# Two normalized residual convolutions, 3x3 and then 5x5, on half images

A Trainium2 kernel in raw Bass, and a series of changes to it. Each change is traced through the code, then its result is given.

Each image is handled as two halves, and the conv5 of a half runs `LAG` = 3 steps behind its conv3. The sync queue loads row bands into six `x_bands` slots and residual rows into two `x_own` slots, and, with the pool for half 1, moves conv3 results from `mid` into three `mid_bands` slots. The vector and scalar engines take statistics, normalize the bands and split them into high and low parts. The tensor engine accumulates the products of weight parts and band parts in PSUM banks 0 to 3 for conv3 and 4 to 7 for conv5, and its code is a set of branch-linked blocks. Every ordering between engines is an explicit semaphore count.

## The inputs

The reference program's inputs, by name, type and shape:

~~~text
x: float32 [16, 32, 128, 128]
L0_conv_weight: float32 [32, 32, 3, 3]
L0_conv_threshold: float32 [1]
L1_conv_kernel: float32 [32, 32, 5, 5]
L1_conv_bias: float32 [32]
~~~

## The kernel

This version passes the check below. Parts that the changes do not touch are left out, as marked.

~~~python
from contextlib import ExitStack
import concourse.bass as bass
import concourse.mybir as mybir
F32 = mybir.dt.float32
F16 = mybir.dt.float16
U32 = mybir.dt.uint32
ALU = mybir.AluOpType
ACT = mybir.ActivationFunctionType
AX = mybir.AxisListType
C = 32
Q = 4
P = Q * C
K3, K5 = 3, 5
GROUP = 2
EPS = 1e-5
BANKS = 4
LAG = 3
ALONE = 8
MEMBERS = Q * GROUP
T3, T5 = K3 * K3, K5 * K5
X3_BANK, X5_BANK = 0, 4
X_SLOTS, MID_SLOTS = 2, 5
XB_SLOTS, MB_SLOTS = 6, 3
SPARE = 4
PIECES = 2
PIX = 2.0 ** 7
WTOP = 2.0 ** 14
def two_blocks(nc, x, w3_dram, thr_dram, w5_dram, bias_dram, mix_dram, out):
    N, _, H, W = x.shape
    HALVES = 2 * N
    STEPS = HALVES + LAG
    PITCH = W + 4
    A = H // (2 * Q * Q)
    R3, R5 = A * Q + K3 - 1, A * Q + K5 - 1
    with ExitStack() as ctx:
        def sbuf(name, shape, dt=F32):
            return ctx.enter_context(nc.sbuf_tensor(name, shape, dt))
        def sem(name):
            return ctx.enter_context(nc.semaphore(name))
        mv_dram = nc.dram_tensor("mv_scratch", (N, P, 2, 2), F32, kind="Internal").ap()
# ... lines 41 to 90 left out
        psum = ctx.enter_context(nc.psum_tensor("psum", [P, 8, A * W], F32))
# ... lines 92 to 105 left out
        x_own_in = [sem(f"x_own_in{n}") for n in range(X_SLOTS)]
        out_stored = [sem(f"out_stored{n}") for n in range(MID_SLOTS)]
        x3_hi_go = sem("x3_hi_go")
        x3_lo_go = sem("x3_lo_go")
        bank3_go = sem("bank3_go")
        x5_hi_go = sem("x5_hi_go")
        x5_lo_go = sem("x5_lo_go")
        w3_go = sem("w3_go")
        apart_go = sem("apart_go")
        c3_whole = sem("c3_whole")
        a5_whole = sem("a5_whole")
        high3_whole = sem("high3_whole")
        b5_whole = sem("b5_whole")
        members_mixed = sem("members_mixed")
        mv_ready = sem("mv_ready")
        mv_out = sem("mv_out")
        mv_in = sem("mv_in")
        mix_loaded = sem("mix_loaded")
        mid1_moved = sem("mid1_moved")
# ... lines 125 to 146 left out
        def has3(s):
            return 0 <= s < HALVES
        def has5(s):
            return LAG <= s < HALVES + LAG
        def exchanged(s):
            if s == 2:
                return [("x", 2)]
            if not (LAG <= s < HALVES and s % 2):
                return []
            return [("mid", s // 2)] + ([("x", (s + 3) // 2)] if (s + 3) // 2 < N else [])
        EXCHANGES = [s for s in range(HALVES) if exchanged(s)]
        def exchange_number(s):
            return EXCHANGES.index(s) + 1
        LATE = HALVES - LAG - 1
        HALF_BANKS = BANKS // 2
        LAST = HALVES - 1
        LAST_GROUPS = (slice(HALF_BANKS, BANKS), slice(0, HALF_BANKS))
        def added_before(k, b):
            return BANKS * min(k, LATE) + HALF_BANKS * max(k - LATE, 0) + b
        def column(kind):
            return slice(0, 1) if kind == "x" else slice(1, 2)
        ROOTS = [("x", 0), ("x", 1), ("mid", 0)] + [stat for t in range(HALVES) for stat in exchanged(t)]
        MOVES = Q * Q + 2
        ON_SCALAR = range(1, LAG + 1)
        CLEARED = 4 + XB_SLOTS + 2 * MB_SLOTS
        def quad(q):
            return slice(q * C, (q + 1) * C)
        def own_rows(image, r, j):
            return image.rearrange("c (r i m j) w -> r j c (i m) w", r=2, i=BANKS, j=Q)[r, j]
        def as_rows(t, j, slot, banks=slice(0, BANKS)):
            return t[quad(j), slot, banks, :].rearrange("p i (m w) -> p (i m) w", w=W)
        def band(r, i, halo):
            first = A * Q * (BANKS * r + i) - halo
            return max(first, 0), min(first + A * Q + 2 * halo, H), max(-first, 0)
        def pad_rows(r, halo):
            return (0, slice(0, halo)) if r == 0 else (Q - 1, slice(A * Q + halo, A * Q + 2 * halo))
        def piece(h, i, j):
            first = A * i - (1 if j >= 2 and i else 0)
            last = A * (i + 1) + (1 if j < 2 and i + 1 < BANKS else 0)
            top = 2 + j + A * (first - A * i)
            return (mid_bands[quad(i), h % MB_SLOTS, top:top + A * (last - first - 1) + 1:A, :],
                    as_rows(mid, j, h % MID_SLOTS)[:, first:last, :])
        block = ctx.enter_context(nc.Block())
        @block.sync
        def _(sp):
            def load_own(h):
                for j in range(Q):
                    sp.dma_start(as_rows(x_own, j, h % X_SLOTS), own_rows(x[h // 2], h % 2, j),
                                 ).then_inc(x_own_in[h % X_SLOTS], 16)
            def store_out(k, banks, quads=range(Q)):
                for j in quads:
                    sp.dma_start(own_rows(out[k // 2], k % 2, j)[:, A * banks.start:A * banks.stop, :],
                                 as_rows(mid, j, k % MID_SLOTS, banks)).then_inc(out_stored[k % MID_SLOTS], 16)
            def load_bands(h):
                for i in range(Q):
                    y0, y1, at = band(h % 2, i, 1)
                    sp.dma_start(x_bands[quad(i), h % XB_SLOTS, at:at + y1 - y0, :], x[h // 2][:, y0:y1, :],
                                 ).then_inc(x_bands_in[h % XB_SLOTS], 16)
            def move_mid(h):
                sp.wait_ge(mid_made, PIECES * (h + 1))
                for i in range(Q):
                    for j in range(Q):
                        to, rows = piece(h, i, j)
                        sp.dma_start(to, rows).then_inc(mid_bands_in[h % MB_SLOTS], 16)
            def move_edges(n, source, to):
                sp.wait_ge(mid_made, PIECES * (2 * n + source + 1))
                for e in range(2):
                    if source < to:
                        sp.dma_start(mid_bands[quad(0), (2 * n + 1) % MB_SLOTS, e, :],
                                     mid[quad(2 + e), 2 * n % MID_SLOTS, BANKS - 1, (A - 1) * W:A * W],
                                     ).then_inc(mid_bands_in[(2 * n + 1) % MB_SLOTS], 16)
                    else:
                        sp.dma_start(mid_bands[quad(Q - 1), 2 * n % MB_SLOTS, 2 + A * Q + e, :],
                                     mid[quad(e), (2 * n + 1) % MID_SLOTS, 0, 0:W],
                                     ).then_inc(mid_bands_in[2 * n % MB_SLOTS], 16)
            for q in range(Q // 2):
                sp.dma_start(w3[quad(q), :, :], w3_dram.rearrange("i a b o -> i (a b) o")).then_inc(w3_loaded, 16)
            load_bands(0)
            load_bands(1)
            for q in range(Q):
                sp.dma_start(w5[quad(q), :, :], w5_dram.rearrange("i a b o -> i (a b) o")).then_inc(w_loaded, 16)
            load_bands(2)
            load_bands(3)
            load_own(0)
            load_own(1)
            sp.wait_ge(mid_made, PIECES)
            load_own(2)
            move_mid(0)
            move_edges(0, 1, 0)
            load_bands(4)
            load_own(3)
            move_edges(0, 0, 1)
            load_bands(5)
            move_mid(2)
            load_bands(6)
            load_bands(7)
            sp.wait_ge(a5_whole, 1)
            load_own(LAG + 1)
            move_edges(1, 1, 0)
            move_edges(1, 0, 1)
            move_mid(LAG)
            load_own(LAG + 2)
            load_bands(8)
            for s in range(LAG + 1, STEPS + 1):
                if has5(s - 1):
                    k = s - 1 - LAG
                    if k < LATE:
                        sp.wait_ge(out_added, BANKS * (k + 1))
                        store_out(k, slice(0, BANKS))
                    elif k == LAST:
                        for g, banks in enumerate(LAST_GROUPS):
                            sp.wait_ge(last_out, g + 1)
                            store_out(k, banks, range(Q // 2))
                    else:
                        sp.wait_ge(late_added, k - LATE + 1)
                        store_out(k, slice(HALF_BANKS, BANKS))
                        sp.wait_ge(out_added, added_before(k, HALF_BANKS))
                        store_out(k, slice(0, HALF_BANKS))
                if has3(s + XB_SLOTS - 1):
                    sp.wait_ge(norm1, s + 1)
                    load_bands(s + XB_SLOTS - 1)
                if has3(s):
# ... lines 269 to 274 left out
            for n in range(MID_SLOTS):
                sp.wait_ge(out_stored[n], 16 * Q * sum(1 if k < LATE else 2 for k in range(n, HALVES, MID_SLOTS)))
        @block.gpsimd
        def _(pool):
            for t in (x3_hi, x3_lo, x5_hi, x5_lo):
                nc.gpsimd.memset(t[:, :, 0:2], 0.0)
                nc.gpsimd.memset(t[:, :, PITCH - 2:PITCH], 0.0).then_inc(zeroed, 1)
            cleared = 4
            for n in range(XB_SLOTS):
                pool.wait_ge(zeroed, cleared)
                q, at = pad_rows(n % 2, 1)
                nc.gpsimd.memset(x_bands[quad(q), n, at, :], 0.0).then_inc(zeroed, 1)
                cleared += 1
            for n in range(MB_SLOTS):
                for r in range(2):
                    pool.wait_ge(zeroed, cleared)
                    q, at = pad_rows(r, 2)
                    nc.gpsimd.memset(mid_bands[quad(q), n, at, :], 0.0).then_inc(zeroed, 1)
                    cleared += 1
            pool.wait_ge(zeroed, CLEARED)
            pool.wait_ge(w5_bounded, 1)
            nc.gpsimd.tensor_scalar(w5[:, :, :], w5[:, :, :], wfac[:, 1:2], None, ALU.mult).then_inc(w5_scaled, 1)
            pool.wait_ge(w5_hi_made, 1)
            nc.gpsimd.tensor_tensor(s5_lo[:, :, :], w5[:, :, :], s5_hi[:, :, :], ALU.subtract).then_inc(w5_split, 1)
            pool.wait_ge(mid_made, PIECES * 2)
            for i in range(Q):
                for j in range(Q):
                    to, rows = piece(1, i, j)
                    pool.dma_start(to, rows).then_inc(mid1_moved, 16)
            def add_out(k, b):
                pool.wait_ge(conv5_out, added_before(k, b + 1))
                m = mid[:, k % MID_SLOTS, b, :]
                nc.gpsimd.tensor_tensor(m, m, conv_out[:, b, :], ALU.add).then_inc(out_added, 1)
            for k in range(LAST):
                for b in range(BANKS if k < LATE else HALF_BANKS):
                    add_out(k, b)
                if k == LATE + 1:
                    pool.wait_ge(bias_loaded, 16 * Q)
                    pool.wait_ge(norm2, HALVES)
                    m = mid[:, LAST % MID_SLOTS, :, :]
                    nc.gpsimd.tensor_scalar(m, m, bias[:, 0:1], None, ALU.add).then_inc(bias_added, 1)
        @block.scalar
        def _(act):
            def take_root(stat):
                act.wait_ge(var_ready, ROOTS.index(stat) + 1)
                at = column(stat[0])
                nc.scalar.activation(root[:, at], gvar[:, at], ACT.Sqrt).then_inc(root_ready, 1)
            def high3(h):
                act.wait_ge(norm1, h + 1)
                if h:
                    act.wait_ge(high3_whole, h)
                nc.scalar.activation(x3_hi[:, :, 2:2 + W], x_bands[:, h % XB_SLOTS, :, :], ACT.Copy).then_inc(hi3_done, 1)
                act.drain().then_inc(x3_hi_go, 1)
            def high3_first():
                act.wait_ge(scale_known, 1)
                act.wait_ge(zeroed, CLEARED)
                nc.scalar.activation(x3_hi[:, :, 2:2 + W], x_bands[:, 0, :, :], ACT.Identity,
                                     bias=nbias[:, 0:1], scale=gscale[:, 0:1]).then_inc(act_scaled, 1)
                act.wait_ge(act_scaled, 1)
                q, at = pad_rows(0, 1)
                nc.scalar.activation(x3_hi[quad(q), at, 2:2 + W], zeros[quad(q), 0:W].rearrange("p (a w) -> p a w", w=W),
                                     ACT.Copy).then_inc(hi3_done, 1)
                act.drain().then_inc(x3_hi_go, 1)
            def high5_first():
                nonlocal by_scalar
                by_scalar += 1
                act.wait_ge(scale_known, 3)
                act.wait_ge(mid_bands_in[0], 16 * MOVES)
                nc.scalar.activation(x5_hi[:, :, 2:2 + W], mid_bands[:, 0, :, :], ACT.Identity,
                                     bias=nbias[:, 1:2], scale=gscale[:, 1:2]).then_inc(act_scaled, 1)
                act.wait_ge(act_scaled, by_scalar)
                q, at = pad_rows(0, 2)
                nc.scalar.activation(x5_hi[quad(q), at, 2:2 + W], zeros[quad(q), :].rearrange("p (a w) -> p a w", w=W),
                                     ACT.Copy).then_inc(hi5_done, 1)
            def high_w5():
                act.wait_ge(w5_scaled, 1)
                nc.scalar.activation(s5_hi[:, :, :], w5[:, :, :], ACT.Copy).then_inc(w5_hi_made, 1)
            def high5(k):
                act.wait_ge(norm2, k + 1)
                if k:
                    act.wait_ge(a5_whole, k)
                nc.scalar.activation(x5_hi[:, :, 2:2 + W], mid_bands[:, k % MB_SLOTS, :, :], ACT.Copy).then_inc(hi5_done, 1)
            def scale_by(which, v):
                nonlocal by_scalar
                by_scalar += 1
                at = slice(which, which + 1)
                nc.scalar.activation(v, v, ACT.Identity, bias=nbias[:, at], scale=gscale[:, at]).then_inc(act_scaled, 1)
                act.wait_ge(act_scaled, by_scalar)
            def normalize3(h):
                act.wait_ge(scale_known, 1 if h < 2 else 2)
                act.wait_ge(x_bands_in[h % XB_SLOTS], 16 * Q * (h // XB_SLOTS + 1))
                act.wait_ge(bn_x, BANKS * (h + 1))
                scale_by(0, x_bands[:, h % XB_SLOTS, :, :])
                q, at = pad_rows(h % 2, 1)
                nc.scalar.activation(x_bands[quad(q), h % XB_SLOTS, at, :],
                                     zeros[quad(q), 0:W].rearrange("p (a w) -> p a w", w=W), ACT.Copy).then_inc(norm1, 1)
            def normalize5(k):
                n = k % MB_SLOTS
                act.wait_ge(scale_known, 3 + k // 2)
                act.wait_ge(mid_bands_in[n], 16 * (MOVES * (k // MB_SLOTS + 1) - (Q * Q if n == 1 else 0)))
                if k == 1:
                    act.wait_ge(mid1_moved, 16 * Q * Q)
                scale_by(1, mid_bands[:, n, :, :])
                q, at = pad_rows(k % 2, 2)
                nc.scalar.activation(mid_bands[quad(q), n, at, :],
                                     zeros[quad(q), :].rearrange("p (a w) -> p a w", w=W), ACT.Copy).then_inc(norm2, 1)
            def take_conv5(k, b):
                if k == 0 and b == 0:
                    act.wait_ge(bias_loaded, 16 * Q)
                act.wait_ge(b5_whole, k + 1)
                if k:
                    act.wait_ge(out_added, added_before(k - 1, b + 1))
                nc.scalar.activation(conv_out[:, b, :], psum[:, X5_BANK + b, :], ACT.Identity,
                                     bias=bias[:, 0:1], scale=unscale[:, 1:2]).then_inc(conv5_out, 1)
            def spread_stats(s):
                e = exchange_number(s)
                act.wait_ge(mv_ready, e)
                act.dma_start(mv_dram[e - 1], mv[:, :, :]).then_inc(mv_out, 16)
            def gather_stats(s):
                e = exchange_number(s)
                act.wait_ge(mv_out, 16 * e)
                act.dma_start(every_mv[:, :, :, :].rearrange("p q k v -> p (q k v)"),
                              mv_dram[e - 1:e].rearrange("a q k v -> a (q k v)").to_broadcast([P, 4 * P]),
                              ).then_inc(mv_in, 16)
            act.dma_start(thr[:, :], thr_dram.rearrange("(a o) -> a o", a=1).to_broadcast([P, 1])).then_inc(thr_loaded, 16)
            for q in range(Q // 2, Q):
                act.dma_start(w3[quad(q), :, :], w3_dram.rearrange("i a b o -> i (a b) o")).then_inc(w3_loaded, 16)
            act.dma_start(mix_in[:, :], mix_dram).then_inc(mix_loaded, 16)
            for q in range(Q):
                act.dma_start(bias[quad(q), :], bias_dram.rearrange("(o a) -> o a", a=1)).then_inc(bias_loaded, 16)
            by_scalar = 1
            act.wait_ge(zeros_set, 1)
# ... lines 407 to 410 left out
            for s in range(STEPS + 1):
# ... lines 412 to 418 left out
                if s == LAG:
                    act.wait_ge(w5_split, 1)
                if has5(s):
                    act.drain().then_inc(x5_hi_go, 1)
                if s == LAG:
                    spread_stats(s - 1)
                if gathered:
                    gather_stats(s - 1)
                    for stat in gathered:
                        take_root(stat)
                if s == 0:
                    high3(1)
                    high_w5()
                    take_root(("x", 1))
                    normalize3(2)
                elif s == 1:
                    high3(2)
                    normalize3(3)
                elif s == 2:
                    high3(3)
                    take_root(("mid", 0))
                    high5_first()
                else:
                    if has5(s + 1):
                        normalize5(s + 1 - LAG)
                    if has3(s + 1):
                        high3(s + 1)
                    if has5(s + 1):
                        high5(s + 1 - LAG)
                if exchanged(s) and s >= LAG:
# ... lines 449 to 455 left out
        def _(dve):
# ... lines 457 to 462 left out
            def own_step(ins):
                steps_w[0] += 1
                ins.then_inc(wchain, 1)
                dve.wait_ge(wchain, steps_w[0])
            def stat_step(ins):
                steps_g[0] += 1
                ins.then_inc(gstep, 1)
                dve.wait_ge(gstep, steps_g[0])
            def over_partitions(to, src):
                n = src.shape[1]
                own_step(nc.vector.tensor_copy(across[:, 0:n, :], src.unsqueeze(2).to_broadcast([P, n, C])))
                own_step(nc.vector.transpose(turned[:, 0:n, :].rearrange("p n c -> p (n c)"),
                                             across[:, 0:n, :].rearrange("p n c -> p (n c)")))
                own_step(nc.vector.tensor_reduce(to, turned[:, 0:n, :], AX.X, ALU.add))
            def largest(w, n):
                own_step(nc.vector.tensor_reduce(bound[:, n:n + 1], w[:, :, :].rearrange("p t o -> p (t o)"), AX.X,
                                                 ALU.max, apply_absolute_value=True))
            def power_of_two(n):
                at = slice(n, n + 1)
                own_step(nc.vector.tensor_scalar(power[:, at], total[:, at], 2.0 ** -100, None, ALU.max))
                own_step(nc.vector.tensor_scalar(power[:, at].bitcast(U32), power[:, at].bitcast(U32), 0x7F800000, None,
                                                 ALU.bitwise_and))
                own_step(nc.vector.reciprocal(wfac[:, at], power[:, at]))
                own_step(nc.vector.tensor_scalar(wfac[:, at], wfac[:, at], WTOP, None, ALU.mult))
            def undo_power(n):
                at = slice(n, n + 1)
                nc.vector.tensor_scalar(unscale[:, at], power[:, at], 1.0 / (WTOP * PIX), None, ALU.mult)
            def split_w3():
                own_step(nc.vector.tensor_scalar(w3n[:, :, :], w3n[:, :, :], wfac[:, 0:1], None, ALU.mult))
                own_step(nc.vector.tensor_copy(s3_hi[:, :, :], w3n[:, :, :]))
                nc.vector.tensor_tensor(s3_lo[:, :, :], w3n[:, :, :], s3_hi[:, :, :], ALU.subtract).then_inc(w3_go, 1)
            def setup3():
                dve.wait_ge(w3_loaded, 16 * Q)
# ... lines 496 to 512 left out
            def stats_in(h, banks):
                dve.wait_ge(x_bands_in[h % XB_SLOTS], 16 * Q * (h // XB_SLOTS + 1))
                for b in banks:
                    rows = x_bands[:, h % XB_SLOTS, 1 + A * b:1 + A * (b + 1), :]
                    nc.vector.bn_stats(bn_in[:, h // 2 % 2, h % 2, b, :], rows.rearrange("p a w -> p (a w)")).then_inc(bn_x, 1)
            def aggregate(kind, n, told=None):
                if kind == "x":
                    dve.wait_ge(bn_x, BANKS * 2 * (n + 1))
                    src = bn_in[:, n % 2, :, :, :]
                else:
                    dve.wait_ge(bn_mid, BANKS * 2 * (n + 1))
                    src = bn_out[:, :, :, :]
                ins = nc.vector.bn_aggr(mv[:, 0 if kind == "x" else 1, :], src.rearrange("p r b k -> p (r b k)"))
                if told is not None:
                    ins.then_inc(told, 1)
            def set_apart(kind, n):
                at = 0 if kind == "x" else 1
                dve.wait_ge(bn_x if kind == "x" else bn_mid, BANKS * 2 * (n + 1))
                src = bn_in[:, n % 2, :, :, :] if kind == "x" else bn_out[:, :, :, :]
                stat_step(nc.vector.bn_aggr(mv[:, at, :], src.rearrange("p r b k -> p (r b k)")))
                dve.wait_ge(mix_loaded, 16)
                for v in range(2):
                    nc.vector.tensor_scalar(apart[:, v, :], which, mv[:, at, v:v + 1], None, ALU.mult).then_inc(apart_go, 1)
            def combine(stat):
                at = column(stat[0])
                dve.wait_ge(members_mixed, ROOTS.index(stat) + 1)
                stat_step(nc.vector.tensor_copy(members[:, :, :].rearrange("p v r -> p (v r)"), psum[:, X5_BANK, 0:2 * MEMBERS]))
                nc.vector.scalar_tensor_tensor(product[:, 0, 0:MEMBERS], members[:, 1, :], 1.0, ones[:, 0:MEMBERS],
                                               ALU.mult, ALU.mult, accum_out=sums[:, 0, at])
                stat_step(nc.vector.scalar_tensor_tensor(product[:, 1, 0:MEMBERS], members[:, 0, :], 1.0, ones[:, 0:MEMBERS],
                                                         ALU.mult, ALU.mult, accum_out=gmean[:, at]))
                stat_step(nc.vector.tensor_scalar(deviation[:, 0:MEMBERS], members[:, 0, :], float(MEMBERS), gmean[:, at],
                                                  ALU.mult, ALU.subtract))
                stat_step(nc.vector.scalar_tensor_tensor(product[:, 0, 0:MEMBERS], deviation[:, 0:MEMBERS], 1.0 / MEMBERS,
                                                         deviation[:, 0:MEMBERS], ALU.mult, ALU.mult,
                                                         accum_out=sums[:, 1, at]))
                nc.vector.scalar_tensor_tensor(gvar[:, at], sums[:, 0, at], EPS, sums[:, 1, at],
                                               ALU.add, ALU.add).then_inc(var_ready, 1)
# ... lines 551 to 563 left out
            def scale_of(stat):
                at = column(stat[0])
                dve.wait_ge(root_ready, ROOTS.index(stat) + 1)
                stat_step(nc.vector.reciprocal(rinv[:, at], root[:, at]))
                stat_step(nc.vector.tensor_tensor(newton[:, at], gvar[:, at], rinv[:, at], ALU.mult))
                stat_step(nc.vector.tensor_tensor(newton[:, at], newton[:, at], rinv[:, at], ALU.mult))
                stat_step(nc.vector.tensor_scalar(newton[:, at], newton[:, at], -0.5, 1.5, ALU.mult, ALU.add))
                stat_step(nc.vector.scalar_tensor_tensor(gscale[:, at], rinv[:, at], PIX, newton[:, at],
                                                         ALU.mult, ALU.mult))
                if stat[0] == "mid" or stat[1] < 2:
                    nc.vector.scalar_tensor_tensor(nbias[:, at], gmean[:, at], -1.0, gscale[:, at],
                                                   ALU.mult, ALU.mult).then_inc(scale_known, 1)
            def normalize3(h):
                dve.wait_ge(x_bands_in[h % XB_SLOTS], 16 * Q * (h // XB_SLOTS + 1))
                v = x_bands[:, h % XB_SLOTS if h else SPARE, :, :]
                nc.vector.tensor_scalar(v, x_bands[:, h % XB_SLOTS, :, :], gmean[:, 0:1], gscale[:, 0:1], ALU.subtract, ALU.mult).then_inc(scaled, 1)
                dve.wait_ge(scaled, h + 1 - (len(ON_SCALAR) if h else 0))
                q, at = pad_rows(h % 2, 1)
                pad = x_bands[quad(q), h % XB_SLOTS if h else SPARE, at, :]
                if h:
                    nc.vector.memset(pad, 0.0).then_inc(norm1, 1)
                else:
                    nc.vector.memset(pad, 0.0).then_inc(first_cleared, 1)
                    dve.wait_ge(first_cleared, 1)
                    nc.vector.drain().then_inc(norm1, 1)
            def normalize5_first():
                dve.wait_ge(mid_bands_in[0], 16 * MOVES)
                dve.wait_ge(hi5_done, 1)
                v = mid_bands[:, 0, :, :]
                nc.vector.tensor_scalar(v, v, gmean[:, 1:2], gscale[:, 1:2], ALU.subtract, ALU.mult).then_inc(mid_scaled, 1)
                dve.wait_ge(mid_scaled, 1)
                q, at = pad_rows(0, 2)
                nc.vector.memset(mid_bands[quad(q), 0, at, :], 0.0).then_inc(first_cleared, 1)
                dve.wait_ge(first_cleared, 2)
                nc.vector.drain().then_inc(norm2, 1)
            def low3(h):
                dve.wait_ge(hi3_done, h + 1)
                if h:
                    dve.wait_ge(c3_whole, h)
                nc.vector.tensor_tensor(x3_lo[:, :, 2:2 + W], x_bands[:, h % XB_SLOTS if h else SPARE, :, :], x3_hi[:, :, 2:2 + W],
                                        ALU.subtract).then_inc(x3_lo_go, 1)
            def low5(k):
                dve.wait_ge(hi5_done, k + 1)
                if k:
                    dve.wait_ge(b5_whole, k)
                nc.vector.tensor_tensor(x5_lo[:, :, 2:2 + W], mid_bands[:, k % MB_SLOTS, :, :], x5_hi[:, :, 2:2 + W],
                                        ALU.subtract).then_inc(x5_lo_go, 1)
            def take_conv3(h):
                if h >= MID_SLOTS:
                    dve.wait_ge(out_stored[h % MID_SLOTS], 16 * Q * (h // MID_SLOTS))
                dve.wait_ge(x_own_in[h % X_SLOTS], 16 * Q * (h // X_SLOTS + 1))
                dve.wait_ge(c3_whole, h + 1)
                each = BANKS // PIECES
                for p in range(PIECES):
                    at = slice(each * p, each * (p + 1))
                    nc.vector.scalar_tensor_tensor(mid[:, h % MID_SLOTS, at, :],
                                                   psum[:, X3_BANK + at.start:X3_BANK + at.stop, :], unscale[:, 0:1],
                                                   x_own[:, h % X_SLOTS, at, :], ALU.mult, ALU.add).then_inc(mid_made, 1)
                dve.drain().then_inc(bank3_go, 1)
            def stats_out(h):
                for b in range(BANKS):
                    dve.wait_ge(mid_made, PIECES * h + b * PIECES // BANKS + 1)
                    nc.vector.bn_stats(bn_out[:, h % 2, b, :], mid[:, h % MID_SLOTS, b, :]).then_inc(bn_mid, 1)
            def take_late(k):
                dve.wait_ge(b5_whole, k + 1)
                if k == LATE:
                    dve.wait_ge(bias_loaded, 16 * Q)
                    dve.wait_ge(out_added, BANKS * LATE)
                else:
                    dve.wait_ge(late_added, k - LATE)
                at = slice(HALF_BANKS, BANKS)
                nc.vector.tensor_scalar(conv_out[:, at, :], psum[:, X5_BANK + at.start:X5_BANK + at.stop, :],
                                        unscale[:, 1:2], bias[:, 0:1], ALU.mult, ALU.add).then_inc(late_out, 1)
            def add_late(k):
                dve.wait_ge(late_out, k - LATE + 1)
                m = mid[:, k % MID_SLOTS, HALF_BANKS:BANKS, :]
                nc.vector.tensor_tensor(m, m, conv_out[:, HALF_BANKS:BANKS, :], ALU.add).then_inc(late_added, 1)
            setup3()
            stats_in(0, range(BANKS))
            stats_in(1, range(BANKS))
            set_apart("x", 0)
            dve.wait_ge(w_loaded, 16 * Q)
            largest(w5, 1)
            dve.drain().then_inc(bank3_go, 1)
            combine(("x", 0))
            scale_of(("x", 0))
            dve.wait_ge(zeroed, CLEARED)
            normalize3(0)
            over_partitions(total[:, 1:2], bound[:, 1:2])
            power_of_two(1)
            undo_power(1)
            low3(0)
            nc.vector.drain().then_inc(w5_bounded, 1)
            stats_in(2, range(BANKS))
            stats_in(3, range(BANKS))
            set_apart("x", 1)
            take_conv3(0)
            low3(1)
            combine(("x", 1))
            scale_of(("x", 1))
            stats_out(0)
            take_conv3(1)
            low3(2)
            stats_out(1)
            set_apart("mid", 0)
            take_conv3(2)
            combine(("mid", 0))
            scale_of(("mid", 0))
            low3(LAG)
            normalize5_first()
            low5(0)
            stats_in(4, range(BANKS))
            stats_in(5, range(BANKS))
# ... lines 677 to 716 left out
                    low3(s + 1)
            dve.wait_ge(b5_whole, LAST + 1)
            dve.wait_ge(bias_added, 1)
            for at in LAST_GROUPS:
                m = mid[:, LAST % MID_SLOTS, at, :]
                nc.vector.scalar_tensor_tensor(m, psum[:, X5_BANK + at.start:X5_BANK + at.stop, :], unscale[:, 1:2], m,
                                               ALU.mult, ALU.add).then_inc(last_out, 1)
        @block.tensor
        def _(pe):
            def columns(k):
                for dx in sorted(range(k), key=lambda d: abs(d - k // 2)):
                    x0 = 2 - k // 2 + dx
                    yield dx, x0, max(0, 2 - x0), min(W, W + 2 - x0)
            def pairs(w, src, k, bank, start=False, every=None):
                for dx, x0, c0, c1 in columns(k):
                    for dy in range(1, k):
                        at = dx * k + k - 1 - dy
                        for i in range(Q):
                            for J in range(2):
                                top = 2 * J + dy
                                ins = nc.tensor.matmul(
                                    psum[2 * C * J:2 * C * (J + 1), bank + i, :].rearrange("p (a w) -> p a w", a=A)[:, :, c0:c1],
                                    w[quad(i), at:at + 2, :].rearrange("p t o -> p (t o)"),
                                    src[quad(i), top:top + A * (A - 1) + 1:A, x0 + c0:x0 + c1],
                                    start=start and dx == k // 2 and dy == 1, stop=True, skip_group_check=True,
                                    tile_position=(i * C, 2 * C * J))
                    if dx == 1 and every is not None:
                        pe.nop().then_inc(every, -1)
                return ins
            def singles(w, src, k, bank):
                for dx, x0, c0, c1 in columns(k):
                    for i in range(Q):
                        for j in range(Q):
                            dy = 0 if j % 2 == 0 else k - 1
                            at = dx * k + k - 1 - dy
                            ins = nc.tensor.matmul(
                                psum[quad(j), bank + i, :].rearrange("p (a w) -> p a w", a=A)[:, :, c0:c1], w[quad(i), at, :],
                                src[quad(i), j + dy:j + dy + A * (A - 1) + 1:A, x0 + c0:x0 + c1],
                                start=False, stop=True, skip_group_check=True, tile_position=(i * C, j * C))
                return ins
            def pairs3_high():
                pe.wait_ge(bank3_go, 1)
                pe.wait_ge(x3_hi_go, 1)
                pairs(s3_hi, x3_hi, K3, X3_BANK, start=True, every=x3_hi_go)
                pairs(s3_lo, x3_hi, K3, X3_BANK, every=bank3_go)
            def pairs3_low():
                pe.wait_ge(x3_lo_go, 1)
                pairs(s3_hi, x3_lo, K3, X3_BANK, every=x3_lo_go)
            def singles3():
                singles(s3_hi, x3_hi, K3, X3_BANK)
                singles(s3_lo, x3_hi, K3, X3_BANK).then_inc(high3_whole, 1)
                singles(s3_hi, x3_lo, K3, X3_BANK).then_inc(c3_whole, 1)
            def pairs5_high():
                pe.wait_ge(x5_hi_go, 1)
                pairs(s5_hi, x5_hi, K5, X5_BANK, start=True, every=x5_hi_go)
                pairs(s5_lo, x5_hi, K5, X5_BANK)
            def singles5():
                pe.wait_ge(x5_lo_go, 1)
                singles(s5_hi, x5_lo, K5, X5_BANK)
                singles(s5_hi, x5_hi, K5, X5_BANK)
                singles(s5_lo, x5_hi, K5, X5_BANK).then_inc(a5_whole, 1)
            def pairs5_low():
                pairs(s5_hi, x5_lo, K5, X5_BANK, every=x5_lo_go).then_inc(b5_whole, 1)
            def mix_members(stat):
                pe.wait_ge(apart_go, 2 * (ROOTS.index(stat) + 1))
                nc.tensor.matmul(psum[:, X5_BANK, 0:2 * MEMBERS], mix, apart[:, :, :].rearrange("p v r -> p (v r)"),
                                 start=True, stop=True).then_inc(members_mixed, 1)
            def keep_warm(n):
                for _ in range(n):
                    nc.tensor.matmul(psum[:, X5_BANK + 3, :], warm[:, 0:P], warm[:, :], start=True, stop=True)
            only = [pe.engine]
            step = pe.alloc_register("step")
            pe.reg_mov(step, 0)
            pe.br("lead_start")
            with nc.body("lead_conv", valid_engines=only):
                pairs3_high()
                pairs3_low()
                singles3()
                pe.reg_add(step, step, 1)
                pe.br_eq(step, 1, on_true="lead_x1", on_false="lead_later")
            with nc.body("lead_x1", valid_engines=only):
                mix_members(("x", 1))
                keep_warm(4)
# ... lines 800 to 805 left out
            with nc.body("lead_start", valid_engines=only):
                pe.wait_ge(warm_set, 1)
                pe.wait_ge(mix_loaded, 16)
                mix_members(("x", 0))
                keep_warm(14)
                pe.wait_ge(w3_go, 1)
                pe.br("lead_conv")
            with nc.body("lead_mid", valid_engines=only):
                mix_members(("mid", 0))
                keep_warm(4)
                pe.br("lead_end")
            nc.switch_bb("lead_end")
            pe.addr_align(256, offset=0, max_nops=0)
            pe.br("whole_step")
            with nc.body("whole_step", valid_engines=only):
                hint = pe.mark_branch_hint_location()
                pairs3_high()
                pairs3_low()
            with nc.body("conv5", valid_engines=only):
                pairs5_high()
                pe.br_lt(step, HALVES, on_true="conv3_rest", on_false="conv5_rest")
            with nc.body("conv3_rest", valid_engines=only):
                singles3()
            with nc.body("conv5_rest", valid_engines=only):
                singles5()
                pe.reg_add(step, step, 1)
                pairs5_low()
                pe.br_lt(step, HALVES, on_true="whole_step", on_false="last_steps").branch_hint(hint)
            with nc.body("last_steps", valid_engines=only):
                pe.br_lt(step, STEPS, on_true="conv5", on_false="all_done")
            nc.switch_bb("all_done")
_INS = ["x", "L0_conv_weight", "L0_conv_threshold", "L1_conv_kernel", "L1_conv_bias"]
def kernel(**inputs):
# ... lines 839 to 843 left out
    for name in _INS:
# ... lines 845 to 848 left out
        args.append(nc.dram_tensor(name + "_dram", a.shape, mybir.dt.from_np(a.dtype), kind="ExternalInput").ap())
# ... lines 850 to 855 left out
    args.append(nc.dram_tensor("mix_dram", mix.shape, F32, kind="ExternalInput").ap())
    shape = arrays["x_dram"].shape
    args.append(nc.dram_tensor("out_dram", shape, F32, kind="ExternalOutput").ap())
# ... lines 859 to 861 left out
~~~

## The check

Each version is built for the chip and then run in the instruction-level simulator with its race detector on. The run must end, and the outputs must be finite and agree with the reference within bounds. A version can fail by a data race (a PSUM bank conflict among them), a semaphore race, a deadlock, NaN or inf, wrong values, a read of memory that it has not written, or a refusal by the build. The simulator fills memory that was never written with NaN and refuses most reads of bytes that still belong to an earlier tile.

## Change 1, to the kernel above

~~~diff
--- before.py
+++ after.py
@@ -23,6 +23,7 @@
 XB_SLOTS, MB_SLOTS = 6, 3
 SPARE = 4
 PIECES = 2
+IN_FLIGHT = 3
 PIX = 2.0 ** 7
 WTOP = 2.0 ** 14
 def two_blocks(nc, x, w3_dram, thr_dram, w5_dram, bias_dram, mix_dram, out):
@@ -189,22 +190,33 @@
         block = ctx.enter_context(nc.Block())
         @block.sync
         def _(sp):
-            def load_own(h):
+            def landed(i, before, before_base, own, own_base):
+                if i < IN_FLIGHT:
+                    sp.wait_ge(before, 16 * (before_base + Q - IN_FLIGHT + i + 1))
+                else:
+                    sp.wait_ge(own, 16 * (own_base + i + 1 - IN_FLIGHT))
+            def load_own(h, behind=None):
                 for j in range(Q):
+                    if behind is not None:
+                        landed(j, *behind, x_own_in[h % X_SLOTS], Q * (h // X_SLOTS))
                     sp.dma_start(as_rows(x_own, j, h % X_SLOTS), own_rows(x[h // 2], h % 2, j),
                                  ).then_inc(x_own_in[h % X_SLOTS], 16)
             def store_out(k, banks, quads=range(Q)):
                 for j in quads:
                     sp.dma_start(own_rows(out[k // 2], k % 2, j)[:, A * banks.start:A * banks.stop, :],
                                  as_rows(mid, j, k % MID_SLOTS, banks)).then_inc(out_stored[k % MID_SLOTS], 16)
-            def load_bands(h):
+            def load_bands(h, behind=None):
                 for i in range(Q):
+                    if behind is not None:
+                        landed(i, *behind, x_bands_in[h % XB_SLOTS], Q * (h // XB_SLOTS))
                     y0, y1, at = band(h % 2, i, 1)
                     sp.dma_start(x_bands[quad(i), h % XB_SLOTS, at:at + y1 - y0, :], x[h // 2][:, y0:y1, :],
                                  ).then_inc(x_bands_in[h % XB_SLOTS], 16)
-            def move_mid(h):
+            def move_mid(h, paced=False):
                 sp.wait_ge(mid_made, PIECES * (h + 1))
                 for i in range(Q):
+                    if paced and i > 1:
+                        sp.wait_ge(mid_bands_in[h % MB_SLOTS], 16 * Q * (i - 1))
                     for j in range(Q):
                         to, rows = piece(h, i, j)
                         sp.dma_start(to, rows).then_inc(mid_bands_in[h % MB_SLOTS], 16)
@@ -224,22 +236,23 @@
             load_bands(0)
             load_bands(1)
             for q in range(Q):
+                landed(q, x_bands_in[1], 0, w_loaded, 0)
                 sp.dma_start(w5[quad(q), :, :], w5_dram.rearrange("i a b o -> i (a b) o")).then_inc(w_loaded, 16)
-            load_bands(2)
-            load_bands(3)
-            load_own(0)
-            load_own(1)
+            load_bands(2, (w_loaded, 0))
+            load_bands(3, (x_bands_in[2], 0))
+            load_own(0, (x_bands_in[3], 0))
+            load_own(1, (x_own_in[0], 0))
             sp.wait_ge(mid_made, PIECES)
-            load_own(2)
-            move_mid(0)
+            load_own(2, (x_own_in[1], 0))
+            move_mid(0, paced=True)
             move_edges(0, 1, 0)
-            load_bands(4)
-            load_own(3)
+            load_bands(4, (mid_bands_in[0], MOVES - Q))
+            load_own(3, (x_bands_in[4], 0))
             move_edges(0, 0, 1)
-            load_bands(5)
-            move_mid(2)
-            load_bands(6)
-            load_bands(7)
+            load_bands(5, (x_own_in[1], Q))
+            move_mid(2, paced=True)
+            load_bands(6, (mid_bands_in[2], Q * Q - Q))
+            load_bands(7, (x_bands_in[0], Q))
             sp.wait_ge(a5_whole, 1)
             load_own(LAG + 1)
             move_edges(1, 1, 0)
~~~

The change adds waits on the sync queue so that the early `load_bands`, `load_own`, `w5` and `move_mid` transfers are issued with a limited number in flight. Two things are to be checked: whether every count that `landed` and the paced `move_mid` wait for is reached by transfers already issued, and whether data consumers still wait for full counts, with the partial counts used only for pacing.

`IN_FLIGHT` is 3 and `Q` is 4, so transfers 0, 1 and 2 of a group wait on `before` for its base plus 2, 3 and 4 transfers, and transfer 3 waits on `own` for its base plus 1. `load_bands(4, (mid_bands_in[0], MOVES - Q))` ends at 18, which `move_mid(0)` with 16 and `move_edges(0, 1, 0)` with 2 supply. The paced `move_mid` waits for 4 and 8 transfers with 8 and 12 issued. These counts are reachable.

Consumers keep full counts: `stats_in` waits for `16 * Q * (h // XB_SLOTS + 1)`, and `largest(w5, 1)` follows `w_loaded` at `16 * Q`.

The partial waits themselves are the fault. `load_bands(1)` puts four transfers on `x_bands_in[1]` with no wait between them, and the first `w5` transfer then waits for 32. Any two of the four can make 32; the Trainium skill's DMA page says that an intermediate value does not tell which bytes have landed. This is the first partial wait on the queue, so the semaphore race is met there. On a chip it would only loosen the pacing, since no reader relies on it.

Verdict: it fails with a semaphore race.

Result: the version failed with a semaphore race.

~~~text
SemaphoreRace: SP (I-63) waits for semaphore $113 x_bands_in1 >= 32, which can be met by SP (I-58) (incremented it to 16), SP (I-59) (incremented it to 32) and also by SP (I-60) (incremented it to 48), SP (I-61) (incremented it to 64): on hardware the wait may pass after either.
~~~

## Change 2, to the kernel above

~~~diff
--- before.py
+++ after.py
@@ -575,11 +575,13 @@
                                                    ALU.mult, ALU.mult).then_inc(scale_known, 1)
             def normalize3(h):
                 dve.wait_ge(x_bands_in[h % XB_SLOTS], 16 * Q * (h // XB_SLOTS + 1))
-                v = x_bands[:, h % XB_SLOTS if h else SPARE, :, :]
-                nc.vector.tensor_scalar(v, x_bands[:, h % XB_SLOTS, :, :], gmean[:, 0:1], gscale[:, 0:1], ALU.subtract, ALU.mult).then_inc(scaled, 1)
+                if h == 0:
+                    dve.wait_ge(hi3_done, 1)
+                v = x_bands[:, h % XB_SLOTS, :, :]
+                nc.vector.tensor_scalar(v, v, gmean[:, 0:1], gscale[:, 0:1], ALU.subtract, ALU.mult).then_inc(scaled, 1)
                 dve.wait_ge(scaled, h + 1 - (len(ON_SCALAR) if h else 0))
                 q, at = pad_rows(h % 2, 1)
-                pad = x_bands[quad(q), h % XB_SLOTS if h else SPARE, at, :]
+                pad = x_bands[quad(q), h % XB_SLOTS, at, :]
                 if h:
                     nc.vector.memset(pad, 0.0).then_inc(norm1, 1)
                 else:
@@ -600,7 +602,7 @@
                 dve.wait_ge(hi3_done, h + 1)
                 if h:
                     dve.wait_ge(c3_whole, h)
-                nc.vector.tensor_tensor(x3_lo[:, :, 2:2 + W], x_bands[:, h % XB_SLOTS if h else SPARE, :, :], x3_hi[:, :, 2:2 + W],
+                nc.vector.tensor_tensor(x3_lo[:, :, 2:2 + W], x_bands[:, h % XB_SLOTS, :, :], x3_hi[:, :, 2:2 + W],
                                         ALU.subtract).then_inc(x3_lo_go, 1)
             def low5(k):
                 dve.wait_ge(hi5_done, k + 1)
~~~

The change drops the spare slot for the first half, so the vector engine's `normalize3(0)` scales slot 0 of `x_bands` in place after waiting for `hi3_done`, and `low3(0)` reads it there. Two things are to be checked: whether `hi3_done` at 1 implies that `high3_first` has finished reading slot 0, and whether `low3(0)` has finished reading slot 0 before `load_bands(6)` refills it.

`high3_first` reads `x_bands[:, 0, :, :]` in its first activation, which increments `act_scaled`. The scalar engine then runs `act.wait_ge(act_scaled, 1)` before it issues the pad-row activation that carries `hi3_done`. A count of 1 on `hi3_done` therefore means that the read of slot 0 is complete. The other reader, `stats_in(0)`, is complete too, because `set_apart("x", 0)` waited for `bn_x` at 8. The earlier wait closes no circle: `high3_first` needs `scale_known` at 1 and `zeroed` at `CLEARED`, and `scale_of(("x", 0))` and the pool supply both before `normalize3(0)` starts.

`low3(0)` follows the waits on `scaled` and `first_cleared`, so it reads finished values, and it increments `x3_lo_go` when it completes. `pairs3_low` waits for that count, `singles3` then raises `c3_whole`, and only after it does `take_conv3(0)` raise `mid_made`. `load_bands(6)`, which refills slot 6 % 6 = 0, stands behind `move_mid(2)`, which waits for `mid_made` at 6. The read is over long before the refill is issued.

Verdict: it passes the check.

Result: the version passed the check.

## Change 3, on top of change 2

~~~diff
--- before.py
+++ after.py
@@ -21,7 +21,6 @@
 X3_BANK, X5_BANK = 0, 4
 X_SLOTS, MID_SLOTS = 2, 5
 XB_SLOTS, MB_SLOTS = 6, 3
-SPARE = 4
 PIECES = 2
 PIX = 2.0 ** 7
 WTOP = 2.0 ** 14
@@ -112,6 +111,7 @@
         x5_lo_go = sem("x5_lo_go")
         w3_go = sem("w3_go")
         apart_go = sem("apart_go")
+        code_touched = sem("code_touched")
         c3_whole = sem("c3_whole")
         a5_whole = sem("a5_whole")
         high3_whole = sem("high3_whole")
@@ -223,9 +223,9 @@
                 sp.dma_start(w3[quad(q), :, :], w3_dram.rearrange("i a b o -> i (a b) o")).then_inc(w3_loaded, 16)
             load_bands(0)
             load_bands(1)
+            load_bands(2)
             for q in range(Q):
                 sp.dma_start(w5[quad(q), :, :], w5_dram.rearrange("i a b o -> i (a b) o")).then_inc(w_loaded, 16)
-            load_bands(2)
             load_bands(3)
             load_own(0)
             load_own(1)
@@ -292,15 +292,17 @@
                     nc.gpsimd.memset(mid_bands[quad(q), n, at, :], 0.0).then_inc(zeroed, 1)
                     cleared += 1
             pool.wait_ge(zeroed, CLEARED)
-            pool.wait_ge(w5_bounded, 1)
-            nc.gpsimd.tensor_scalar(w5[:, :, :], w5[:, :, :], wfac[:, 1:2], None, ALU.mult).then_inc(w5_scaled, 1)
-            pool.wait_ge(w5_hi_made, 1)
-            nc.gpsimd.tensor_tensor(s5_lo[:, :, :], w5[:, :, :], s5_hi[:, :, :], ALU.subtract).then_inc(w5_split, 1)
             pool.wait_ge(mid_made, PIECES * 2)
             for i in range(Q):
                 for j in range(Q):
                     to, rows = piece(1, i, j)
                     pool.dma_start(to, rows).then_inc(mid1_moved, 16)
+                if i == 1:
+                    pool.wait_ge(w5_bounded, 1)
+                    nc.gpsimd.tensor_scalar(w5[:, :, :], w5[:, :, :], wfac[:, 1:2], None, ALU.mult).then_inc(w5_scaled, 1)
+                elif i == 2:
+                    pool.wait_ge(w5_hi_made, 1)
+                    nc.gpsimd.tensor_tensor(s5_lo[:, :, :], w5[:, :, :], s5_hi[:, :, :], ALU.subtract).then_inc(w5_split, 1)
             def add_out(k, b):
                 pool.wait_ge(conv5_out, added_before(k, b + 1))
                 m = mid[:, k % MID_SLOTS, b, :]
@@ -644,21 +646,17 @@
             stats_in(0, range(BANKS))
             stats_in(1, range(BANKS))
             set_apart("x", 0)
-            dve.wait_ge(w_loaded, 16 * Q)
-            largest(w5, 1)
             dve.drain().then_inc(bank3_go, 1)
             combine(("x", 0))
             scale_of(("x", 0))
+            stats_in(2, range(BANKS))
             dve.wait_ge(zeroed, CLEARED)
             normalize3(0)
-            over_partitions(total[:, 1:2], bound[:, 1:2])
-            power_of_two(1)
-            undo_power(1)
             low3(0)
-            nc.vector.drain().then_inc(w5_bounded, 1)
-            stats_in(2, range(BANKS))
             stats_in(3, range(BANKS))
             set_apart("x", 1)
+            dve.wait_ge(w_loaded, 16 * Q)
+            largest(w5, 1)
             take_conv3(0)
             low3(1)
             combine(("x", 1))
@@ -666,6 +664,10 @@
             stats_out(0)
             take_conv3(1)
             low3(2)
+            over_partitions(total[:, 1:2], bound[:, 1:2])
+            power_of_two(1)
+            undo_power(1)
+            nc.vector.drain().then_inc(w5_bounded, 1)
             stats_out(1)
             set_apart("mid", 0)
             take_conv3(2)
@@ -725,12 +727,12 @@
                                                ALU.mult, ALU.add).then_inc(last_out, 1)
         @block.tensor
         def _(pe):
-            def columns(k):
-                for dx in sorted(range(k), key=lambda d: abs(d - k // 2)):
+            def columns(k, part=slice(None)):
+                for dx in sorted(range(k), key=lambda d: abs(d - k // 2))[part]:
                     x0 = 2 - k // 2 + dx
                     yield dx, x0, max(0, 2 - x0), min(W, W + 2 - x0)
-            def pairs(w, src, k, bank, start=False, every=None):
-                for dx, x0, c0, c1 in columns(k):
+            def pairs(w, src, k, bank, start=False, every=None, part=slice(None)):
+                for dx, x0, c0, c1 in columns(k, part):
                     for dy in range(1, k):
                         at = dx * k + k - 1 - dy
                         for i in range(Q):
@@ -768,10 +770,6 @@
                 singles(s3_hi, x3_hi, K3, X3_BANK)
                 singles(s3_lo, x3_hi, K3, X3_BANK).then_inc(high3_whole, 1)
                 singles(s3_hi, x3_lo, K3, X3_BANK).then_inc(c3_whole, 1)
-            def pairs5_high():
-                pe.wait_ge(x5_hi_go, 1)
-                pairs(s5_hi, x5_hi, K5, X5_BANK, start=True, every=x5_hi_go)
-                pairs(s5_lo, x5_hi, K5, X5_BANK)
             def singles5():
                 pe.wait_ge(x5_lo_go, 1)
                 singles(s5_hi, x5_lo, K5, X5_BANK)
@@ -789,7 +787,7 @@
             only = [pe.engine]
             step = pe.alloc_register("step")
             pe.reg_mov(step, 0)
-            pe.br("lead_start")
+            pe.br("fetch_second")
             with nc.body("lead_conv", valid_engines=only):
                 pairs3_high()
                 pairs3_low()
@@ -816,15 +814,32 @@
                 mix_members(("mid", 0))
                 keep_warm(4)
                 pe.br("lead_end")
-            nc.switch_bb("lead_end")
-            pe.addr_align(256, offset=0, max_nops=0)
-            pe.br("whole_step")
+            with nc.body("lead_end", valid_engines=only):
+                pe.addr_align(256, offset=0, max_nops=0)
+                pe.br("whole_step")
             with nc.body("whole_step", valid_engines=only):
                 hint = pe.mark_branch_hint_location()
                 pairs3_high()
                 pairs3_low()
+                pe.br("conv5")
+            with nc.body("fetch_second", valid_engines=only):
+                pe.nop().then_inc(code_touched, 1)
+                pe.br("fetch_third")
             with nc.body("conv5", valid_engines=only):
-                pairs5_high()
+                pe.wait_ge(x5_hi_go, 1)
+                pairs(s5_hi, x5_hi, K5, X5_BANK, start=True, every=x5_hi_go)
+                pe.br("conv5_more")
+            with nc.body("fetch_third", valid_engines=only):
+                pe.nop().then_inc(code_touched, 1)
+                pe.br("fetch_fourth")
+            with nc.body("conv5_more", valid_engines=only):
+                pairs(s5_lo, x5_hi, K5, X5_BANK, part=slice(0, 3))
+                pe.br("conv5_last")
+            with nc.body("fetch_fourth", valid_engines=only):
+                pe.nop().then_inc(code_touched, 1)
+                pe.br("lead_start")
+            with nc.body("conv5_last", valid_engines=only):
+                pairs(s5_lo, x5_hi, K5, X5_BANK, part=slice(3, K5))
                 pe.br_lt(step, HALVES, on_true="conv3_rest", on_false="conv5_rest")
             with nc.body("conv3_rest", valid_engines=only):
                 singles3()
~~~

The change moves the `w5` bounding later on the vector engine, moves the `w5` scaling and splitting into the pool's `mid1_moved` loop, and divides the tensor engine's code into chained blocks. Two things are to be checked: whether the new block chain runs every conv5 matmul once per step in order, and whether `w5_scaled` can arrive while `high_w5` precedes `take_root(("x", 1))`.

`pe.br("fetch_second")` passes through three blocks of one `nop` each to `lead_start`, and `whole_step` ends in `pe.br("conv5")`. For `K5` the column order is 2, 1, 3, 0, 4. `conv5` runs all five with `s5_hi`, `conv5_more` takes 2, 1, 3 with `s5_lo`, and `conv5_last` takes 0, 4. Each of these products runs once per conv5 step, and of these three calls only the `s5_hi` one has `start=True`.

`high_w5` waits for `w5_scaled` at 1 and stands in step 0 before `take_root(("x", 1))`. The pool's scaling that raises `w5_scaled` now follows `pool.wait_ge(mid_made, PIECES * 2)`, a count of 4. `take_conv3(0)` gives 2; the other 2 come from `take_conv3(1)`.

On the vector engine `take_conv3(1)` follows `scale_of(("x", 1))`, which waits for `root_ready` at 2. `take_root(("x", 1))` makes that second increment, and it is queued behind `high_w5`. The scalar engine waits for the pool, the pool for the vector engine, and the vector engine for the scalar engine. `w5_bounded`, also behind `take_conv3(1)`, cannot arrive either. Nothing moves again.

Verdict: it deadlocks.

Result: the version deadlocked.

~~~text
DeadlockException: Deadlock detected!
simulate(): machine quiescent with 17 timeline(s) still parked — deadlock:
  core 0 I-105: parked on SemWait { wait: SyncWait { sync_type: semaphore, id: 158, ant_name: Some("mid_made"), wait_mode: sem_ge_imm, wait_value: Some(4), wait_reg: None }, receive_overhead_ns: 0 }
  core 0 I-1179: parked on SemWait { wait: SyncWait { sync_type: semaphore, id: 158, ant_name: Some("mid_made"), wait_mode: sem_ge_imm, wait_value: Some(4), wait_reg: None }, receive_overhead_ns: 8 }
  core 0 I-1469: parked on SemWait { wait: SyncWait { sync_type: semaphore, id: 105, ant_name: Some("w5_scaled"), wait_mode: sem_ge_imm, wait_value: Some(1), wait_reg: None }, receive_overhead_ns: 8 }
[cut]
~~~

## Change 4, to the kernel above

~~~diff
--- before.py
+++ after.py
@@ -112,6 +112,7 @@
         x5_lo_go = sem("x5_lo_go")
         w3_go = sem("w3_go")
         apart_go = sem("apart_go")
+        code_touched = sem("code_touched")
         c3_whole = sem("c3_whole")
         a5_whole = sem("a5_whole")
         high3_whole = sem("high3_whole")
@@ -189,16 +190,20 @@
         block = ctx.enter_context(nc.Block())
         @block.sync
         def _(sp):
-            def load_own(h):
+            def load_own(h, behind=None, count=0):
                 for j in range(Q):
+                    if behind is not None and j == 1:
+                        sp.wait_ge(behind, 16 * count)
                     sp.dma_start(as_rows(x_own, j, h % X_SLOTS), own_rows(x[h // 2], h % 2, j),
                                  ).then_inc(x_own_in[h % X_SLOTS], 16)
             def store_out(k, banks, quads=range(Q)):
                 for j in quads:
                     sp.dma_start(own_rows(out[k // 2], k % 2, j)[:, A * banks.start:A * banks.stop, :],
                                  as_rows(mid, j, k % MID_SLOTS, banks)).then_inc(out_stored[k % MID_SLOTS], 16)
-            def load_bands(h):
+            def load_bands(h, behind=None, count=0):
                 for i in range(Q):
+                    if behind is not None and i == 1:
+                        sp.wait_ge(behind, 16 * count)
                     y0, y1, at = band(h % 2, i, 1)
                     sp.dma_start(x_bands[quad(i), h % XB_SLOTS, at:at + y1 - y0, :], x[h // 2][:, y0:y1, :],
                                  ).then_inc(x_bands_in[h % XB_SLOTS], 16)
@@ -222,24 +227,24 @@
             for q in range(Q // 2):
                 sp.dma_start(w3[quad(q), :, :], w3_dram.rearrange("i a b o -> i (a b) o")).then_inc(w3_loaded, 16)
             load_bands(0)
-            load_bands(1)
+            load_bands(1, x_bands_in[0], Q)
             for q in range(Q):
                 sp.dma_start(w5[quad(q), :, :], w5_dram.rearrange("i a b o -> i (a b) o")).then_inc(w_loaded, 16)
-            load_bands(2)
-            load_bands(3)
-            load_own(0)
-            load_own(1)
+            load_bands(2, x_bands_in[1], Q)
+            load_bands(3, x_bands_in[2], Q)
+            load_own(0, x_bands_in[3], Q)
+            load_own(1, x_own_in[0], Q)
             sp.wait_ge(mid_made, PIECES)
-            load_own(2)
+            load_own(2, x_own_in[1], Q)
             move_mid(0)
             move_edges(0, 1, 0)
-            load_bands(4)
-            load_own(3)
+            load_bands(4, mid_bands_in[0], MOVES)
+            load_own(3, x_bands_in[4], Q)
             move_edges(0, 0, 1)
-            load_bands(5)
+            load_bands(5, x_own_in[1], 2 * Q)
             move_mid(2)
-            load_bands(6)
-            load_bands(7)
+            load_bands(6, mid_bands_in[2], Q * Q)
+            load_bands(7, x_bands_in[0], 2 * Q)
             sp.wait_ge(a5_whole, 1)
             load_own(LAG + 1)
             move_edges(1, 1, 0)
@@ -723,12 +728,12 @@
                                                ALU.mult, ALU.add).then_inc(last_out, 1)
         @block.tensor
         def _(pe):
-            def columns(k):
-                for dx in sorted(range(k), key=lambda d: abs(d - k // 2)):
+            def columns(k, part=slice(None)):
+                for dx in sorted(range(k), key=lambda d: abs(d - k // 2))[part]:
                     x0 = 2 - k // 2 + dx
                     yield dx, x0, max(0, 2 - x0), min(W, W + 2 - x0)
-            def pairs(w, src, k, bank, start=False, every=None):
-                for dx, x0, c0, c1 in columns(k):
+            def pairs(w, src, k, bank, start=False, every=None, part=slice(None)):
+                for dx, x0, c0, c1 in columns(k, part):
                     for dy in range(1, k):
                         at = dx * k + k - 1 - dy
                         for i in range(Q):
@@ -766,10 +771,6 @@
                 singles(s3_hi, x3_hi, K3, X3_BANK)
                 singles(s3_lo, x3_hi, K3, X3_BANK).then_inc(high3_whole, 1)
                 singles(s3_hi, x3_lo, K3, X3_BANK).then_inc(c3_whole, 1)
-            def pairs5_high():
-                pe.wait_ge(x5_hi_go, 1)
-                pairs(s5_hi, x5_hi, K5, X5_BANK, start=True, every=x5_hi_go)
-                pairs(s5_lo, x5_hi, K5, X5_BANK)
             def singles5():
                 pe.wait_ge(x5_lo_go, 1)
                 singles(s5_hi, x5_lo, K5, X5_BANK)
@@ -814,15 +815,32 @@
                 mix_members(("mid", 0))
                 keep_warm(4)
                 pe.br("lead_end")
-            nc.switch_bb("lead_end")
-            pe.addr_align(256, offset=0, max_nops=0)
-            pe.br("whole_step")
+            with nc.body("lead_end", valid_engines=only):
+                pe.addr_align(256, offset=0, max_nops=0)
+                pe.br("whole_step")
             with nc.body("whole_step", valid_engines=only):
                 hint = pe.mark_branch_hint_location()
                 pairs3_high()
                 pairs3_low()
+                pe.br("conv5")
+            with nc.body("fetch_second", valid_engines=only):
+                pe.nop().then_inc(code_touched, 1)
+                pe.br("fetch_third")
             with nc.body("conv5", valid_engines=only):
-                pairs5_high()
+                pe.wait_ge(x5_hi_go, 1)
+                pairs(s5_hi, x5_hi, K5, X5_BANK, start=True, every=x5_hi_go)
+                pe.br("conv5_more")
+            with nc.body("fetch_third", valid_engines=only):
+                pe.nop().then_inc(code_touched, 1)
+                pe.br("fetch_fourth")
+            with nc.body("conv5_more", valid_engines=only):
+                pairs(s5_lo, x5_hi, K5, X5_BANK, part=slice(0, 3))
+                pe.br("conv5_last")
+            with nc.body("fetch_fourth", valid_engines=only):
+                pe.nop().then_inc(code_touched, 1)
+                pe.br("lead_start")
+            with nc.body("conv5_last", valid_engines=only):
+                pairs(s5_lo, x5_hi, K5, X5_BANK, part=slice(3, K5))
                 pe.br_lt(step, HALVES, on_true="conv3_rest", on_false="conv5_rest")
             with nc.body("conv3_rest", valid_engines=only):
                 singles3()
~~~

The change makes early `load_bands` and `load_own` calls wait, after their first transfer, for an earlier group to land, and divides the tensor engine's conv5 code into blocks with `fetch_` blocks between them. Two things are to be checked: whether each `behind` count is reached by transfers already issued, and whether the block graph is valid with the entry branch at `lead_start` and no branch to `fetch_second`.

`load_bands(1, x_bands_in[0], Q)` waits for 64, which is all four transfers of `load_bands(0)`. Each following group with a `behind` likewise waits for every transfer issued so far on that semaphore; counted in transfers of 16, `x_own_in[1]` at 8 counts `load_own(1)` and `load_own(3)`, `mid_bands_in[0]` at 18 counts 16 from `move_mid(0)` and 2 from `move_edges(0, 1, 0)`, `mid_bands_in[2]` at 16 counts `move_mid(2)`, and `x_bands_in[0]` at 8 counts `load_bands(0)` and `load_bands(6)`. No further transfer on those semaphores has been issued at the wait, so each count is reached in one way only and needs nothing from behind it on the queue.

The entry remains `pe.br("lead_start")`. `whole_step`, `conv5` and `conv5_more` each end in an explicit branch, so none falls into a `fetch_` block. Those three blocks branch to defined labels and are never entered, and nothing waits on `code_touched`. The live chain runs `s5_hi` over five columns, then `s5_lo` over `slice(0, 3)` and `slice(3, K5)`, which is the former `pairs5_high` in the same order with `start=True` in the same call.

Verdict: it passes the check.

Result: the version passed the check.
